# A change to a kernel

A Trainium2 kernel in raw Bass. Each change is traced through the code before it is run; then its result is given, and at the end why.

## The inputs

From the reference program:

~~~python
kernel_name = 'mk_decoder_postln_d1_seqx_r4_0e3bf9'
~~~

The reference program's inputs, by name, type and shape:

~~~text
x: float32 [8, 112, 512]
ctx_512: float32 [8, 375, 128]
L0_attn_wq_down: float32 [384, 512]
L0_attn_wq_up: float32 [2048, 384]
L0_attn_wq_rope: float32 [1024, 384]
L0_attn_q_norm_w: float32 [384]
L0_attn_wkv_down: float32 [128, 512]
L0_attn_kv_norm_w: float32 [128]
L0_attn_wkv_up: float32 [4096, 128]
L0_attn_wk_rope: float32 [64, 512]
L0_attn_wo: float32 [512, 2048]
L0_xattn_Wq: float32 [512, 512]
L0_xattn_Wkv_expand: float32 [1024, 128]
L0_xattn_Wout: float32 [512, 512]
L0_ffn_gate_w: float32 [512, 16]
L0_ffn_gate_b: float32 [16]
L0_ffn_ew1: float32 [16, 512, 128]
L0_ffn_eb1: float32 [16, 128]
L0_ffn_ew2: float32 [16, 128, 512]
L0_ffn_eb2: float32 [16, 512]
L0_ffn_sw1: float32 [2, 512, 2048]
L0_ffn_sb1: float32 [2, 2048]
L0_ffn_sw2: float32 [2, 2048, 512]
L0_ffn_sb2: float32 [2, 512]
~~~

## The kernel

This version passes the check below. Parts that the changes do not touch are left out, as marked.

~~~python
from collections import namedtuple
from contextlib import ExitStack
import concourse.bass as bass
from concourse import mybir
ALU = mybir.AluOpType
ACT = mybir.ActivationFunctionType
AX = mybir.AxisListType.X
F32 = mybir.dt.float32
F32R = mybir.dt.float32r
BF16 = mybir.dt.bfloat16
I32 = mybir.dt.int32
P = 128
B, S, D = 8, 112, 512
CTX = 375
T = B * S
# ... lines 16 to 20 left out
GH = 4
# ... lines 22 to 25 left out
E = 16
# ... lines 27 to 89 left out
_q = [("Q", 1, 0), ("Q", 2, 0), ("Q", 3, 0), ("Q", 0, 1), ("G", 0), ("SB", 0), ("Q", 1, 1)]
# ... lines 91 to 97 left out
_start = {
    0: [("SB", 1), ("G", 1), ("Q", 2, 1), ("SB", 2), ("G", 2), ("B", 0), ("B", 1)],
    1: [("B", 2), ("Q", 3, 1)]}
_fill = {
    **_start,
    2: [("G", 3), (NEXT, "SA", 0), ("G", 4)],
    3: [("G", 5), ("B", 3), (NEXT, "SA", 1), (NEXT, "SA", 2), (NEXT, "E", 0), (NEXT, "O", 0)],
    4: [("W", 0), (NEXT, "A", 0), ("G", 6), (NEXT, "R", 0)],
    5: [("W", 1), (NEXT, "E", 1), ("G", 7)],
# ... lines 107 to 109 left out
    9: [(NEXT, "G", 0), ("W", 5), (NEXT, "SB", 0), (NEXT, "Q", 1, 1), ("W", 6)]}
_pe, _act = [("Z", 2), ("S", 0), ("T", 1), "fill"], [("Z", 2), ("T", 1), ("S", 0), "fill"]
_dve, _pool = [("S", 0), ("T", 1), ("Z", 2), ("N", 0), "fill"], [("N", 0), "fill"]
# ... lines 113 to 116 left out
_last = {**_start, 2: [("G", 3), ("G", 4)], 3: [("B", 3), ("G", 5), ("W", 0)], 4: [("G", 6), ("W", 1)],
         5: [("G", 7), ("W", 2)], 6: [("W", 3)]}
ATT_LAST_PE = [
    ("S", 0), ("SB", 1), ("G", 1), ("Q", 2, 1), ("SB", 2), ("G", 2), ("B", 0), ("B", 1), ("S", 1), ("T", 0), ("B", 2),
    ("Q", 3, 1), ("Z", 0), ("S", 2), ("T", 1), ("G", 3), ("G", 4), ("Z", 1), ("S", 3), ("T", 2), ("B", 3), ("G", 5),
    ("W", 0), ("Z", 2), ("S", 4), ("T", 3), ("G", 6), ("W", 1), ("Z", 3), ("T", 4), ("G", 7), ("S", 5), ("S", 6),
    ("Z", 4), ("W", 2), ("T", 5), ("W", 3), ("S", 7), ("Z", 5), ("T", 6), ("K", 0), ("Z", 6), ("W", 4), ("T", 7),
    ("W", 5), ("Z", 7), ("U1", 0), ("U1", 1), ("U1", 2), ("U1", 3), ("W", 6)]
ATT_LAST_ACT = [
    ("S", 0), ("SB", 1), ("G", 1), ("Q", 2, 1), ("SB", 2), ("G", 2), ("B", 0), ("B", 1), ("T", 0), ("S", 1), ("B", 2),
    ("Q", 3, 1), ("Z", 0), ("T", 1), ("S", 2), ("G", 3), ("G", 4), ("Z", 1), ("T", 2), ("S", 3), ("B", 3), ("G", 5),
    ("W", 0), ("Z", 2), ("T", 3), ("S", 4), ("G", 6), ("W", 1), ("Z", 3), ("T", 4), ("CX",), ("S", 5), ("G", 7),
    ("Z", 4), ("S", 6), ("T", 5), ("L",), ("Z", 5), ("T", 6), ("S", 7), ("K", 0), ("ROOT1", 0), ("Z", 6), ("T", 7),
    ("ROW1", 0), ("ROW1", 1), ("SQRT",), ("Z", 7), ("U1", 0), ("U1", 1), ("ROOT1", 1), ("U1", 2), ("U1", 3),
    ("ROW1", 4), ("ROOT1", 2), ("ROW1", 5)]
ATT_LAST_DVE = [
# ... lines 133 to 139 stand in the diff
ATT_LAST_POOL = [
    ("N", 0), ("N", 1), ("N", 2), ("N", 3), ("KZ",), ("N", 4), ("LK",), ("CX",), ("N", 5), ("N", 6), ("L",), ("N", 7)]
X_DONE = [("K", 0)]
X_PRE_PE = [
    ("U1", 4), ("Q", 0), ("V", 0), ("U1", 5), ("S", 0), ("S", 1), ("U1", 6), ("K", 1), ("V", 1), ("S", 2), ("T", 0),
    ("Q", 1), ("S", 3), ("T", 1), ("Z", 0), ("S", 4), ("T", 2)]
X_PRE_ACT = [
    ("U1", 4), ("Q", 0), ("EXP",), ("V", 0), ("U1", 5), ("S", 0), ("K", 1), ("U1", 6), ("V", 1), ("S", 1), ("T", 0),
    ("S", 2), ("Q", 1), ("T", 1), ("S", 3), ("T", 2)]
X_PRE_DVE = [
    ("Q", 0), ("U1", 4), ("S", 0), ("V", 0), ("S", 1), ("U1", 5), ("N", 0), ("K", 1), ("U1", 6), ("S", 2), ("V", 1),
    ("N", 1), ("T", 0), ("N", 2), ("Q", 1), ("S", 3), ("T", 1), ("S", 4), ("N", 3)]
X_PRE_POOL = [("F", 0), ("N", 0), ("F", 1), ("N", 1), ("N", 2), ("N", 3)]
X_PE = [
# ... lines 154 to 163 left out
X_DVE = [
    ("Z", 1), ("T", 2), ("N", 4), ("S", 5), ("T", 3), ("S", 6), (NEXT, "K", 0), ("N", 5), ("T", 4), (NEXT, "Q", 0),
    ("Z", 3), ("T", 5), ("N", 6), ("S", 7), (NEXT, "S", 0), (NEXT, "V", 0), ("N", 7), ("W", 0), ("Z", 5), ("W", 1),
    ("T", 6), (NEXT, "N", 0), (NEXT, "S", 1), ("T", 7), (NEXT, "K", 1), (NEXT, "Q", 1), (NEXT, "N", 1),
    (NEXT, "S", 2), ("W", 2), ("Z", 7), (NEXT, "T", 0), (NEXT, "N", 2), (NEXT, "T", 1), ("W", 3), (NEXT, "S", 3),
    (NEXT, "S", 4), (NEXT, "V", 1), ("W", 4), (NEXT, "N", 3), ("W", 5), ("W", 6)]
X_POOL = [
    (NEXT, "LK"), ("N", 4), (NEXT, "L"), ("Z", 1), ("N", 5), ("X",), ("Z", 3), ("N", 6), ("N", 7), ("Z", 5),
    (NEXT, "N", 0), (NEXT, "N", 1), (NEXT, "N", 2), ("Z", 7), (NEXT, "N", 3)]
X_LAST_PE = [
# ... lines 174 to 182 left out
X_LAST_DVE = [
    ("N", 4), ("Z", 1), ("T", 2), ("S", 5), ("T", 3), ("S", 6), ("N", 5), ("Z", 3), ("T", 4), ("S", 7), ("N", 6),
    ("W", 0), ("T", 5), ("Z", 4), ("STAT2", 0), ("Z", 5), ("N", 7), ("T", 6), ("W", 1), ("W", 2), ("STAT2", 1),
# ... lines 186 to 189 left out
X_LAST_POOL = [
    ("N", 4), ("X",), ("Z", 1), ("N", 5), ("N", 6), ("Z", 3), ("Z", 4), ("N", 7), ("F", 2), ("Z", 5), ("Z", 6),
    ("F", 3), ("Z", 7)]
class Jobs:
    def __init__(self, first, pre, body, last, kinds, done=()):
# ... lines 195 to 201 left out
        self.first = first
        self.end = first + len(self.pre) + len(self.body) * (NG - 1) + len(self.last)
    def count(self, item, g):
        return self.per[item[0]] * g + self.rank[item] + 1
# ... lines 206 to 209 left out
    def base(self, g):
        return self.first + len(self.pre) + len(self.body) * g
    def place(self, places, item, g, number):
        n = places.index(item)
        if places is self.pre and item in PRE_BANK:
            return Place(PRE_BANK[item] - 6, number + n, None, None)
        if n >= 2 and places[n - 2] not in PRE_BANK:
            dg, prev = group_of(places[n - 2])
        elif places is self.pre:
            return Place(n % 2, number + n, None, None)
# ... lines 220 to 222 left out
        return Place(n % 2, number + n, prev, self.count(prev, g + dg))
Place = namedtuple("Place", "bank number prev prev_count")
AJ = Jobs(0, ATT_PRE, ATT_PE, ATT_LAST_PE, "AEOQGBWK")
XJ = Jobs(AJ.end, X_PRE_PE, X_PE, X_LAST_PE, "QKVW", X_DONE)
def turns(fori, jobs, pre, body, last, step):
    def run(order, places, g, number):
        for i in order:
            dg, item = group_of(i)
            step(item, g + dg, jobs.place(places, i, g, number) if i in places else None)
    run(pre, jobs.pre, 0, jobs.first)
# ... lines 233 to 237 left out
def build(nc, d, rows_in, rows_out, out):
    with ExitStack() as ctx:
        def sb(name, shape, dt=F32, at=ctx):
            return at.enter_context(nc.sbuf_tensor(name, shape, dt))
        def pair(name, shape, at=ctx):
# ... lines 243 to 245 left out
        ps = ctx.enter_context(nc.psum_tensor("ps", [P, 8, 512], F32))
        acc = sb("acc", [P, TT, D])
        ident = sb("ident", [P, P])
        one = sb("one", [P, 1])
        eps = sb("eps", [P, 2])
        warm = sb("warm", [P, 1])
        minus = sb("minus", [P, TT])
        stats = sb("stats", [P, TT, 6])
        mv = sb("mv", [P, TT, 2])
        rstd = sb("rstd", [P, TT])
        stage = sb("stage", [P, A_SIZE])
        ws_hi, ws_lo = pair("ws", [P, GH * D])
# ... lines 258 to 263 stand in the diff
        rowsum = sb("rowsum", [P, 2, GH], at=both)
        rowinv = sb("rowinv", [P, 2, GH], at=both)
        att = ExitStack()
        first = ExitStack()
        xT = sb("xT", [P, KD, T], at=first)
        wd = sb("wd", [P, KD, 768], at=first)
        junk = sb("junk", [P, B, D], BF16, at=first)
        sb("over_ro", [P, 9216 - 8704], at=first)
        xT_hi, xT_lo = pair("xT", [P, KD, T], first)
        wd_hi, wd_lo = pair("wd", [P, KD, 768], first)
        wnorm = sb("wnorm", [P, D], at=first)
        nat = sb("nat", [P, 4, D], at=first)
        ss = sb("ss", [P, B, 2], at=first)
# ... lines 277 to 283 stand in the diff
        ru = sb("ru", [P, 2, HALF], at=att)
        ro_hi, ro_lo = pair("ro", [P, 2, HALF], att)
        qr = sb("qr", [P, GH, T], F32R, att)
        ZT_hi, ZT_lo = pair("ZT", [P, GH, T], att)
        qa_hi, qa_lo = pair("qa", [P, GH, T], att)
        qkT_hi, qkT_lo = pair("qkT", [P, KQ + 1, T], att)
        kvN_hi, kvN_lo = pair("kvN", [P, B, LAT], att)
        kr_hi, kr_lo = pair("kr", [P, T], att)
        tab = sb("tab", [P, 4, S], at=att)
        sT = sb("sT", [P, 2, GH * S], at=att)
# ... lines 294 to 321 left out
        both.close()
# ... lines 323 to 381 left out
        a_free = {k: sem(f"att_{k}_free") for k in "AEOQGBW"}
        x_job_hi = {k: sem(f"x_{k}_hi") for k in "QKV"}
        x_free = {k: sem(f"x_{k}_free") for k in "QKVW"}
        (job_done, sc_done, max_done, exp_done, inv_done, norm_done, pt_done,
         pt_hi, pt_free, z_done, z_hi, z_free, rot_add, rot_hi, rot_lo) = map(sem, (
            "job_done sc_done max_done exp_done inv_done norm_done pt_done pt_hi "
# ... lines 388 to 403 left out
        def heads_apart(j, both):
            for h in range(GH):
                r = slice(DXH * h, DXH * (h + 1))
                at = slice(4, 6) if both else slice(4 + j % 2, 5 + j % 2)
                into = slice(0, 2) if both else slice(j % 2, j % 2 + 1)
# ... lines 409 to 416 left out
        rope_keys = (krt, sT)
# ... lines 418 to 420 left out
        def _(sp):
# ... lines 422 to 426 left out
            for dst, name in ((ident, "ident"), (maskf, "mask"), (wnorm, "wnorm")):
                sp.dma_start(dst[:, :], d[name]).then_inc(c_ld, 16)
# ... lines 429 to 457 left out
            def spread_keys(g, half):
                sp.wait_ge(x_free["K"], XJ.count(("K", half), g))
# ... lines 460 to 467 left out
            sp.wait_ge(a_free["B"], NG * GH)
            sp.dma_start(cx[:, :, :], d["ctxT"][:, :, 0:S]).then_inc(cx_ld, 16)
            sp.wait_ge(kz_set, 1)
            sp.wait_ge(a_free["G"], NG * B)
            for half in range(2):
                for a in range(2):
                    sp.dma_start(f32(kb[:, half, a, :, :, :]).rearrange("p b h s -> p b (h s)"),
                                 f32(kz[:, :]).unsqueeze(1).broadcast_to([P, HB, GH * S])).then_inc(kb_zero[half], 16)
            sp.wait_ge(kb_zero[0], 32)
            spread_keys(0, 0)
            sp.wait_ge(a_free["W"], 1 + NG * TT)
# ... lines 479 to 491 left out
            for dst, name in ((gw[:, :, :], "gw"), (gb[:, :], "gb"),
                              (rev[:, :], "rev"), (e2[:, :], "e2"), (rt_c[:, :], "route")):
                sp.dma_start(dst, d[name]).then_inc(b_ld, 16)
# ... lines 495 to 504 left out
        def _(pool):
            def normalise(base, g, b, per):
                m = base + per * g + b
                p = Pt[0:S, b % 2, :].rearrange("p (h k) -> p h k", h=GH)
                pool.wait_ge(inv_done, m + 1)
                nc.gpsimd.tensor_tensor(p, p, rowinv[0:S, b % 2, :].unsqueeze(2).broadcast_to([S, GH, S]),
                                        ALU.mult).then_inc(norm_done, 1)
            def high(dst, src):
                ones = one[:, :].unsqueeze(1) if len(src.shape) == 3 else one[:, :]
                return nc.gpsimd.tensor_tensor(dst, src, ones.broadcast_to(list(src.shape)), ALU.mult)
            def low(dst, src, hi):
                return nc.gpsimd.tensor_tensor(dst, src, f32(hi), ALU.subtract)
            def split_lk(g):
                cols = slice(X_K, X_O)
# ... lines 519 to 524 stand in the diff
            def low_l(g):
                pool.wait_ge(xl_hi, g + 1)
                low(wx_lo[:, X_Q:X_K], stage[:, X_Q:X_K], wx_hi[:, X_Q:X_K]).then_inc(xl_lo, 1)
            pool.sem_inc(zs_lo, 4)
            pool.sem_inc(rot_lo, 1)
            nc.gpsimd.memset(one[:, :], 1.0).then_inc(one_set, 1)
            nc.gpsimd.memset(eps[:, 0:1], RMS_EPS).then_inc(one_set, 1)
            nc.gpsimd.memset(eps[:, 1:2], LN_EPS).then_inc(one_set, 1)
            pool.wait_ge(one_set, 1)
            def att_step(item, g, at):
                kind, j = item[0], item[-1]
                if kind == "O":
                    for k in "EO":
                        pool.wait_ge(a_free[k], AJ.count((k, j), g))
                    nc.gpsimd.tensor_tensor(rt[:, 0, :], rt[:, 0, :], ru[:, 0, :], ALU.subtract)
                    nc.gpsimd.tensor_tensor(rt[:, 1, :], rt[:, 1, :], ru[:, 1, :], ALU.add)\
                      .then_inc(rot_add, 1)
                elif kind == "KR":
# ... lines 543 to 545 left out
                    nc.gpsimd.tensor_tensor(rot[:, 0, :], rot[:, 0, :], rot[:, 1, :], ALU.add).then_inc(kr_rot, 1)
                    pool.wait_ge(kr_rot, j + 1)
                    nc.gpsimd.tensor_tensor(kr_hi[:, cols], rot[:, 0, :], one[:, :].broadcast_to([P, HALF]),
# ... lines 549 to 552 left out
                elif kind == "R":
                    pool.wait_ge(rot_hi, 2 * g + j + 1)
                    pool.wait_ge(pack_ld[1 - j], 16 + 256 * (g + j))
                    if not isinstance(g, int):
                        pool.wait_ge(sc_done, B * g - B + HB * (j + 1))
                    nc.gpsimd.tensor_tensor(ro_lo[:, :, :], rt[:, :, :], f32(ro_hi[:, :, :]),
                                            ALU.subtract).then_inc(rot_lo, 1)
                elif kind == "N":
# ... lines 561 to 572 left out
            pool.wait_ge(a_free["W"], 1 + NG * TT)
            def first_weights(q):
                s, cols = q // 2, slice(D * (q % 2), D * (q % 2) + D)
                dst = slice(D * q, D * q + D)
                pool.wait_ge(f_ld[s], 16)
                high(ws_hi[:, dst], w1f[:, s, cols]).then_inc(fw0_hi, 1)
# ... lines 579 to 581 left out
                low(ws_lo[:, dst], w1f[:, s, cols], ws_hi[:, dst]).then_inc(fw0_lo, 1)
            def split_z(g, j):
                first = j if alone(g, j) else j - 1
# ... lines 585 to 587 left out
                src = zf[:, j // 2 % 2, first % 2:j % 2 + 1, :]
                cols = slice(first * S, (j + 1) * S)
                hi, lo = (x[:, cols].rearrange("p (b s) -> p b s", s=S) for x in (zx_hi, zx_lo))
                high(hi, src).then_inc(zs_hi, j + 1 - first)
                pool.wait_ge(zs_hi, done)
                low(lo, src, hi).then_inc(zs_lo, j + 1 - first)
            def x_step(item, g, at):
                kind, j = item[0], item[-1]
                if kind == "N":
# ... lines 597 to 608 left out
            turns(pool.Fori, XJ, X_PRE_POOL, X_POOL, X_LAST_POOL, x_step)
# ... lines 610 to 613 left out
            def gather(dst, table, index):
                return pool.indirect_dma_start(dst, None, table, bass.IndirectOffsetOnAxis(ap=index, axis=0))
# ... lines 616 to 654 left out
        def _(act):
            def copy(dst, src, **kw):
                return nc.scalar.activation(dst, src, ACT.Copy, **kw)
# ... lines 658 to 662 left out
            for k in range(KD):
                act.wait_ge(w_ld[k], 16)
                copy(wd_hi[:, k, 0:D], wd[:, k, 0:D]).then_inc(in_hi, 1)
                act.wait_ge(x_ld[k], 16)
                copy(xT_hi[:, k, 0:HALF], xT[:, k, 0:HALF]).then_inc(in_hi, 1)
            act.wait_ge(x2_ld, 16)
            copy(xT_hi[:, :, HALF:T], xT[:, :, HALF:T]).then_inc(in_hi, 1)
            act.wait_ge(wk_ld, 16)
            copy(wd_hi[:, :, D:768], wd[:, :, D:768]).then_inc(in_hi, 1)
            act.wait_ge(c_ld, 64)
            copy(identb[0:S, :], ident[0:S, 0:S])
            copy(maskb[0:S, :], maskf[0:S, :]).then_inc(const_done, 1)
# ... lines 675 to 685 left out
            def values(b):
                act.wait_ge(nat_done, b + 1)
                copy(kvN_hi[0:S, b, :], nat[0:S, b % 4, QR:QR + LAT]).then_inc(kvn_hi, 1)
# ... lines 689 to 691 left out
            for lo, hi in A_PIECES:
                copy(wa_hi[:, lo:hi], stage[:, lo:hi]).then_inc(a_hi, 1)
# ... lines 694 to 706 left out
            def split_l(g):
                act.wait_ge(xl_ld, 16 * g + 16)
                copy(wx_hi[:, X_Q:X_K], stage[:, X_Q:X_K]).then_inc(xl_hi, 1)
            def turned(i, t, dst):
                act.wait_ge(lt_done, TT * i + t + 1)
                copy(dst[:, :, t * P:(t + 1) * P],
# ... lines 713 to 721 left out
            def transposed(m, b):
                act.wait_ge(pt_done, m + 1)
                copy(PT_hi[0:S, b % 2, :], ps[0:S, 2 + b % 2, 0:GH * S]).then_inc(pt_hi, 1)
            def att_step(item, g, at):
                kind, j = item[0], item[-1] if len(item) < 3 else item[1]
                if kind in ("A", "Q", "B"):
                    act.wait_ge(job_done, at.number + 1)
                    bank = ps[:, 6 + at.bank, :]
                    if kind == "A":
                        ins = copy(wa_hi[:, A_UP + j * D:A_UP + (j + 1) * D], bank, scale=ATT_SCALE)
                    elif kind == "B":
                        ins = copy(ws_hi[:, j * D:(j + 1) * D], bank)
                    else:
                        ins = copy(qa_hi[:, j, item[2] * HALF:(item[2] + 1) * HALF], bank[:, 0:HALF])
                    ins.then_inc(a_job_hi[kind], 1)
                elif kind == "LAT":
                    act.wait_ge(tr_done, j + 1)
                    copy(qkT_hi[:, :, j * S:(j + 1) * S],
                         ps[:, j, 0:4 * S].rearrange("p (c s) -> p c s", c=4)).then_inc(tr_hi, 1)
                elif kind == "RMS":
# ... lines 742 to 750 stand in the diff
                    copy(ro_hi[:, :, :], rt[:, :, :]).then_inc(rot_hi, 1)
                elif kind == "SA":
                    lo, hi = A_PIECES[j]
                    act.wait_ge(st_ld, 32 * g + 16)
                    copy(wa_hi[:, lo:hi], stage[:, lo:hi]).then_inc(a_hi, 1)
                elif kind == "SB":
                    if j == 0:
                        act.wait_ge(st_ld, 32 * g + 32)
                        act.wait_ge(a_free["A"], AJ.count(("A", KQ - 1), g))
                    elif j == 1:
                        act.wait_ge(job_done, AJ.base(g))
                    copy(part_b(j, wa_hi, ws_hi), stage[:, slice(*B_PIECES[j])]).then_inc(bw_hi, 1)
# ... lines 763 to 766 left out
                elif kind == "Z":
                    act.wait_ge(z_done, B * g + j + 1)
                    copy(ZT_hi[:, :, j * S:(j + 1) * S],
                         ps[:, 4 + j % 2, 0:GH * S].rearrange("p (h s) -> p h s", h=GH))\
                        .then_inc(z_hi, 1)
                elif kind == "CX":
                    act.wait_ge(a_free["B"], NG * GH)
                    act.wait_ge(cx_ld, 16)
                    copy(cx_hi[:, :, :], cx[:, :, :]).then_inc(cxs_hi, 1)
# ... lines 776 to 787 left out
            def x_step(item, g, at):
                kind, j = item[0], item[-1]
                m = NG * B + B * g
                if kind in ("Q", "K", "V"):
                    act.wait_ge(job_done, at.number + 1)
                    bank = ps[:, 6 + at.bank, :]
                    if kind == "Q":
                        ins = copy(qx_hi[:, j * HALF:(j + 1) * HALF], bank[:, 0:HALF], scale=X_SCALE)
                    elif kind == "V":
                        ins = copy(vN_hi[0:S, HB * j:HB * j + HB, :],
                                   bank[0:S, :].rearrange("p (b v) -> p b v", b=HB))
                    else:
                        act.wait_ge(kb_ld[j], 16 + 64 * g)
                        ins = copy(kx[:, j, 0, :], bank[:, 0:HALF])
# ... lines 802 to 806 left out
                elif kind == "Z" and (j % 2 or alone(g, j)):
                    act.wait_ge(z_done, m + j + 1)
                    act.wait_ge(zs_lo, B * g + j + 1)
                    for h, dst, src in heads_apart(j, not alone(g, j)):
                        if h < 2:
                            ins = copy(dst, src)
# ... lines 813 to 815 left out
                elif kind == "X":
                    act.wait_ge(xo_ld, 16 * g + 16)
                    act.wait_ge(x_free["W"], 1 + TT * g)
                    copy(wx_hi[:, X_O:X_SIZE], stage[:, X_O:X_SIZE]).then_inc(xo_hi, 1)
# ... lines 820 to 844 left out
            def split_chunk(c, dst):
                act.wait_ge(f_ld[c % 2], 16 * (c // 2 + 1))
                copy(dst.rearrange("p j n -> p (j n)"), stage[:, (c % 2) * ROW:(c % 2) * ROW + CHUNK])\
                    .then_inc(fw_hi, 1)
            def block_step(kind, i):
                r = i % 2
                if kind == "T":
# ... lines 852 to 854 left out
                    copy(xg[:, r, :, 0, :], ps[:, 5, :].rearrange("p (k s) -> p k s", k=KD)).then_inc(xg_hi, 1)
                elif kind == "W":
# ... lines 857 to 859 left out
                    copy(wg_hi[:, r, :], wg[:, r, 0:CHUNK]).then_inc(rw_hi, 1)
# ... lines 861 to 867 left out
                elif kind == "Y":
# ... lines 869 to 871 left out
                    copy(yb[:, r, :], ps[:, 7, :]).then_inc(yb_copied, 1)
            w1_hi = ws_hi[:, :].rearrange("p (j n) -> p j n", j=FG)
            def unit_step(n, k):
# ... lines 875 to 877 left out
                if (n, k) == (0, 1):
                    act.wait_ge(b_ld, 80)
                    copy(gw_hl[:, :, 0:E], gw[:, :, :]).then_inc(g_hi, 1)
                    copy(e2s[:, :], e2[:, :]).then_inc(e_hi, 1)
                    copy(trib[:, :], rt_c[:, R_TRI:R_TRI + P]).then_inc(g_hi, 1)
# ... lines 883 to 890 left out
                elif (n, k) == (1, 9):
                    act.wait_ge(g_tr, 1)
                    copy(cTs[:, 0:4 * P], ps[0:3 * BIAS, 6, :]).then_inc(e_hi, 1)
                    copy(cTs[:, 4 * P:T], ps[0:3 * BIAS, 7, 0:T - 4 * P]).then_inc(e_hi, 1)
# ... lines 895 to 897 left out
            turns(act.Fori, XJ, X_PRE_ACT, X_ACT, X_LAST_ACT, x_step)
# ... lines 899 to 905 left out
        def _(dve):
            def low(dst, src, hi, **kw):
                return nc.vector.tensor_tensor(dst, src, f32(hi), ALU.subtract)
            def low_scaled(dst, src, hi, scale):
                return nc.vector.scalar_tensor_tensor(dst, src, scale, f32(hi), ALU.mult, ALU.subtract)
            for s_, n in ((pt_free, 2), (z_free, 2), (fw_lo, 4), (h_lo_done, 4),
                          (y_free, 2), (a_free["W"], 1), (x_free["W"], 1)):
# ... lines 913 to 948 left out
            def table(i):
                return tab[:, i, :].unsqueeze(1).broadcast_to([P, HB, S])
            def batches(ap):
                return ap.rearrange("p (b s) -> p b s", b=HB)
            def row_max(m, b):
                dve.wait_ge(sc_done, m + 1)
# ... lines 955 to 964 left out
            def add_output(at, t, free):
                dve.wait_ge(job_done, at.number + 1)
                dve.wait_ge(acc_ld, 16)
                nc.vector.tensor_tensor(acc[:, t, :], ps[:, 6 + at.bank, :], acc[:, t, :], ALU.add)\
# ... lines 969 to 991 left out
            def turned(i, t, dst, hi):
                dve.wait_ge(lt_hi, TT * i + t + 1)
                cols = slice(t * P, (t + 1) * P)
                low(dst[:, :, cols], ps[:, TURN_BANK[i][t], :].rearrange("p (c s) -> p c s", c=KD),
                    hi[:, :, cols]).then_inc(lt_lo, 1)
            def att_step(item, g, at):
                kind, j = item[0], item[-1] if len(item) < 3 else item[1]
                m = B * g + j if kind in ("S", "N", "T", "Z") else None
                if kind in ("A", "Q", "B"):
                    dve.wait_ge(a_job_hi[kind], AJ.count(item, g))
# ... lines 1002 to 1011 left out
                    ins.then_inc(a_free[kind], 1)
                elif kind in "EO":
                    dst = rt if kind == "E" else ru
                    tabs = (0, 1) if kind == "E" else (1, 0)
                    dve.wait_ge(job_done, at.number + 1)
                    if kind == "E":
                        dve.wait_ge(rot_lo, 2 * g + j + 1)
                    for i in range(2):
                        ins = nc.vector.tensor_tensor(batches(dst[:, i, :]),
                                                      batches(ps[:, 6 + at.bank, 0:HALF]),
                                                      table(tabs[i]), ALU.mult)
                    ins.then_inc(a_free[kind], 1)
# ... lines 1024 to 1035 left out
                    for s in range(2):
                        dve.wait_ge(kr_done, 2 * j + s + 1)
                        ins = nc.vector.tensor_tensor(batches(rope_keys[j][:, s, :]),
                                                      batches(ps[:, 2 * j + s, 0:HALF]), table(2 + s), ALU.mult)
                    ins.then_inc(kr_mul, 1)
                elif kind == "SA":
                    lo, hi = A_PIECES[j]
                    dve.wait_ge(a_hi, len(A_PIECES) * g + j + 1)
                    low(wa_lo[:, lo:hi], stage[:, lo:hi], wa_hi[:, lo:hi]).then_inc(a_lo, 1)
                elif kind == "SB":
# ... lines 1046 to 1051 stand in the diff
                    row_inverse(m, j)
                elif kind == "T":
                    transposed(m, j)
                elif kind == "Z":
                    dve.wait_ge(z_hi, m + 1)
                    cols = slice(j * S, (j + 1) * S)
                    low(ZT_lo[:, :, cols], ps[:, 4 + j % 2, 0:GH * S].rearrange("p (h s) -> p h s", h=GH),
                        ZT_hi[:, :, cols]).then_inc(z_free, 1)
                elif kind == "W":
                    add_output(at, j, a_free["W"])
                    if isinstance(g, int):
                        tile_stats(0, j, a_free)
# ... lines 1064 to 1073 left out
            def x_step(item, g, at):
                kind, j = item[0], item[-1]
                m = NG * B + B * g
                if kind in ("Q", "K", "V"):
                    dve.wait_ge(x_job_hi[kind], XJ.count(item, g))
# ... lines 1079 to 1088 left out
                    ins.then_inc(x_free[kind], 1)
                elif kind == "S":
                    row_max(m + j, j)
                elif kind == "N":
# ... lines 1093 to 1095 left out
                elif kind == "Z" and (j % 2 or alone(g, j)):
                    dve.wait_ge(z_done, m + j + 1)
                    dve.wait_ge(zs_lo, B * g + j + 1)
                    for h, dst, src in heads_apart(j, not alone(g, j)):
                        if h >= 2:
                            ins = nc.vector.tensor_copy(dst, src)
                    ins.then_inc(z_free, 1 if alone(g, j) else 2)
                elif kind == "W":
                    add_output(at, j, x_free["W"])
                elif kind == "STAT2":
                    tile_stats(1, j, x_free)
# ... lines 1107 to 1123 left out
            def wide(ap):
                return ap.unsqueeze(2).broadcast_to([P, TT, E])
            def per_expert(ap):
                return ap[:, :].unsqueeze(1).broadcast_to([P, TT, E])
# ... lines 1128 to 1130 left out
            def shifted_logits():
                dve.wait_ge(g_done, 1)
                parts = ps[:, 7, 0:TT * 2 * E].rearrange("p (t a e) -> p t a e", t=TT, a=2)
                then(V.tensor_tensor(logits[:, :, :], parts[:, :, 0, :], per_expert(gb), ALU.add))
                then(V.tensor_tensor(logits[:, :, :], parts[:, :, 1, :], logits[:, :, :], ALU.add))
                then(V.tensor_reduce(g1[:, 0, :], logits[:, :, :], AX, ALU.max))
                then(V.tensor_tensor(soft[:, :, :], logits[:, :, :], wide(g1[:, 0, :]), ALU.subtract))
            def gates():
                dve.wait_ge(g_exp, 1)
                then(V.tensor_reduce(g1[:, 1, :], soft[:, :, :], AX, ALU.add))
# ... lines 1141 to 1148 left out
            def second_left():
                then(V.scalar_tensor_tensor(rest[:, :, :], sel1[:, :, :], -4.0, soft[:, :, :],
                                            ALU.mult, ALU.add))
            def mixture():
                then(V.tensor_tensor(both_[:, :, :], sel1[:, :, :], sel2[:, :, :], ALU.add))
                then(V.tensor_copy(bothb[:, :, :], both_[:, :, :]))
                thrice = [P, TT, 3, E]
                V.tensor_tensor(mix3[:, :, :, 0:E], both_[:, :, :].unsqueeze(2).broadcast_to(thrice),
                                soft[:, :, :].unsqueeze(2).broadcast_to(thrice), ALU.mult).then_inc(g_mix, 1)
            def tokens_before():
                dve.wait_ge(e_one, 4)
                for t in range(TT):
                    ins = V.tensor_tensor(cumb[:, t + 1, :], cumb[:, t, :], bothb[:, t, :], ALU.add)
                    ins.then_inc(cum_done, 1)
                    dve.wait_ge(cum_done, t + 1)
            def block_ends():
                dve.wait_ge(rank_done, 1)
                thr = rt_c[:, R_THR:R_THR + TT].unsqueeze(1).broadcast_to([P, E, TT])
                below = rt_c[:, R_LT:R_LT + E * E].rearrange("p (a b) -> p a b", a=E)
                total = ps[:, 5, TT * E:(TT + 1) * E].unsqueeze(2).broadcast_to([P, E, TT])
                then(V.tensor_tensor(cmp_e[:, :, 0:TT], total, thr, ALU.is_gt))
                then(V.tensor_reduce(nb_e, cmp_e[:, :, 0:TT], AX, ALU.add))
                then(V.tensor_tensor(cmp_e[:, :, :], below, nb_e.unsqueeze(1).broadcast_to([P, E, E]), ALU.mult))
                then(V.tensor_reduce(base_e, cmp_e[:, :, :], AX, ALU.add))
                then(V.tensor_tensor(end_e, base_e, nb_e, ALU.add))
            def slots():
                rank = ps[:, 5, 0:TT * E].rearrange("p (t e) -> p t e", t=TT)
                then(V.scalar_tensor_tensor(rest[:, :, :], base_e.unsqueeze(1).broadcast_to([P, TT, E]), float(P),
                                            rank, ALU.mult, ALU.add))
                then(V.tensor_tensor(eq1[:, :, :], rest[:, :, :], sel1[:, :, :], ALU.mult))
                then(V.tensor_tensor(eq2[:, :, :], rest[:, :, :], sel2[:, :, :], ALU.mult))
                then(V.tensor_reduce(sl[:, 0, :], eq1[:, :, :], AX, ALU.add))
                then(V.tensor_reduce(sl[:, 1, :], eq2[:, :, :], AX, ALU.add))
                V.tensor_copy(sl_i[:, :, :], sl[:, :, :]).then_inc(slot_done, 1)
            def block_experts():
                block_n = rt_c[:, R_BLK:R_BLK + NBLK].unsqueeze(2).broadcast_to([P, NBLK, E])
                then(V.tensor_tensor(cmp_b[:, :, :], end_e.unsqueeze(1).broadcast_to([P, NBLK, E]), block_n,
                                     ALU.is_le))
                then(V.tensor_reduce(eb[:, 0, :], cmp_b[:, :, :], AX, ALU.add))
                then(V.tensor_scalar(eb[:, 1, :], eb[:, 0, :], float(E - 1), float(P), ALU.min, ALU.mult))
                V.tensor_scalar(ix_i[:, :], eb[:, 1, :], rt_c[:, R_PART:R_PART + 1], None, ALU.add)\
# ... lines 1190 to 1195 left out
            def down_tile(n, t):
# ... lines 1197 to 1200 left out
                V.tensor_tensor(acc2[:, t, :], ps[:, 3 + m % 2, :], (acc2 if n else acc)[:, t, :], ALU.add)\
                    .then_inc(y_free, 1)
            def split_chunk(c, dst, hi):
                dve.wait_ge(fw_hi, c - 1)
                low(dst.rearrange("p j n -> p (j n)"), stage[:, (c % 2) * ROW:(c % 2) * ROW + CHUNK],
                    hi.rearrange("p j n -> p (j n)")).then_inc(fw_lo, 1)
            def block_step(kind, i):
# ... lines 1208 to 1216 left out
                elif kind == "H":
                    dve.wait_ge(hu_done, i + 1)
                    dve.wait_ge(rw_lo, i + 1)
                    V.tensor_reduce(hs[:, r, :], ps[:, 6, 0:2 * P].rearrange("p (a s) -> p s a", a=2), AX, ALU.add)\
# ... lines 1221 to 1234 left out
            def unit_step(n, k):
# ... lines 1236 to 1286 left out
                for c, t in combined(n, k):
# ... lines 1288 to 1292 left out
                    V.scalar_tensor_tensor(acc2[:, t, :], yg[:, m % 4, :], pk[:, c, t:t + 1], acc2[:, t, :],
                                           ALU.mult, ALU.add).then_inc(added, 1)
            turns(dve.Fori, AJ, ATT_PRE_DVE, ATT_DVE, ATT_LAST_DVE, att_step)
            turns(dve.Fori, XJ, X_PRE_DVE, X_DVE, X_LAST_DVE, x_step)
# ... lines 1297 to 1300 left out
        def _(pe):
            mm = nc.tensor.matmul
            def product(dst, terms, start=True, stop=True):
                ops = [p for w, x in terms for p in three(w, x)]
                for i, (w, x) in enumerate(ops):
                    ins = mm(dst, w, x, start=start and i == 0, stop=stop and i == len(ops) - 1,
                             skip_group_check=not (start and stop))
# ... lines 1308 to 1313 left out
            for i, (arrived, n) in enumerate(((in_hi, 2), (in_lo, 1), (in_lo, 2))):
                pe.wait_ge(arrived, n)
                for b in range(HB):
                    mm(ps[0:S, b, :], *down_terms(b, 0)[i], start=i == 0, stop=False, skip_group_check=True)
            for r in range(2):
                for k in range(0 if r else 1, KD):
                    pe.wait_ge(in_lo, 2 * k + 2 if r == 0 else 2 * KD + 1)
                    for b in range(HB * r, HB * r + HB):
                        for i, (w, x) in enumerate(down_terms(b, k)):
                            ins = mm(ps[0:S, b, :], w, x, start=k == 0 and i == 0,
                                     stop=k == KD - 1 and i == 2, skip_group_check=True)
# ... lines 1325 to 1332 left out
            def rope_key(half):
                pe.wait_ge(in_lo, 2 * KD + 2)
                for s in range(2):
                    bank = 2 * half + s
                    if half:
                        pe.wait_ge(a_free["A"], AJ.count(("A", s), 0))
                    else:
                        pe.wait_ge(tr_lo, s + 1)
                    cols = slice(half * HALF, (half + 1) * HALF)
                    product(ps[:, bank, 0:HALF],
                            [(two((wd_hi, wd_lo), slice(None), k, slice(D + P * s, D + P * s + P)),
                              two((xT_hi, xT_lo), slice(None), k, cols)) for k in range(KD)])\
                        .then_inc(kr_done, 1)
            def heads(ap):
                return ap.rearrange("p (h s) -> p h s", h=GH)
            def mask(dst, w, x):
                mm(heads(dst), w[0:S, :], x[0:S, :].unsqueeze(1).broadcast_to([S, GH, S]), start=True,
                   stop=False, skip_group_check=True)
            def transposes(m, b):
                pe.wait_ge(norm_done, m + 1)
                pe.wait_ge(pt_free, m + 1)
                for h in range(GH):
                    ins = nc.tensor.transpose(ps[0:S, 2 + b % 2, h * S:(h + 1) * S],
                                              Pt[0:S, b % 2, h * S:(h + 1) * S], ident[0:S, 0:S])
                ins.then_inc(pt_done, 1)
            def weigh(m, b, w):
                pe.wait_ge(pt_free, m + 3)
                pe.wait_ge(z_free, m + 1)
                product(ps[:, 4 + b % 2, 0:GH * S],
                        [(w, two((PT_hi, PT_lo), slice(0, S), b % 2, slice(None)))]).then_inc(z_done, 1)
            def bank_free(free, at):
# ... lines 1364 to 1381 left out
            def att_step(item, g, at):
                kind, j = item[0], item[-1] if len(item) < 3 else item[1]
                if at:
                    bank_free(dict(a_free, K=x_free["K"]), at)
                    if item in AJ.body:
                        before = AJ.first_after(AJ.body, item)
                        if before:
                            pe.wait_ge(a_free[before[0]], AJ.count(before, 0))
                    bank = ps[:, 6 + at.bank, :]
                if kind == "K":
                    x_job(kind, j, 0, bank).then_inc(job_done, 1)
# ... lines 1393 to 1417 left out
                elif kind == "Q":
                    pe.wait_ge(a_free["A"], AJ.count(("A", KQ - 1), g))
# ... lines 1420 to 1428 left out
                                          two(ws, slice(None), slice(j * D, (j + 1) * D)))])
                elif kind == "W":
                    pe.wait_ge(z_free, 2 + B * g + last_batch(j) + 1)
                    pe.wait_ge(a_free["B"], AJ.count(("B", GH - 1), g))
                    ins = product(bank, [(two((ZT_hi, ZT_lo), slice(None), h, slice(j * P, (j + 1) * P)),
                                          two(ws, slice(None), slice(h * D, (h + 1) * D)))
                                         for h in range(GH)])
                elif kind == "G":
                    if isinstance(g, int) and g == 0 and j == 0:
                        keys_ready()
# ... lines 1439 to 1451 stand in the diff
                    pe.wait_ge(exp_done, B * g + j + 1)
                    pe.wait_ge(a_free["G"], AJ.count(("G", j), g))
                    for h in range(GH):
                        ins = nc.tensor.transpose(ps[0:S, j % 2, h * S:(h + 1) * S],
                                                  sT[0:S, j % 2, h * S:(h + 1) * S], ident[0:S, 0:S])
                    ins.then_inc(sc_done, 1)
                elif kind == "T":
                    transposes(B * g + j, j)
                elif kind == "Z":
                    weigh(B * g + j, j, two((kvN_hi, kvN_lo), slice(0, S), j, slice(None)))
# ... lines 1462 to 1491 left out
            def x_step(item, g, at):
                kind, j = item[0], item[-1]
                m = NG * B + B * g
                if at:
                    bank_free(x_free, at)
                    if isinstance(g, int) and g == 0 and item in XJ.pre[:2]:
                        before = AJ.first_after(XJ.pre, item)
                        pe.wait_ge(a_free["W"], AJ.count(before, NG - 1) + 1)
                    elif (NEXT,) + item in XJ.body[:2]:
                        before = XJ.first_after(XJ.body, (NEXT,) + item)
                        pe.wait_ge(x_free[before[0]], XJ.count(before, 0))
                    x_job(kind, j, g, ps[:, 6 + at.bank, :]).then_inc(job_done, 1)
                elif kind == "S":
# ... lines 1505 to 1511 stand in the diff
                        ins = mm(ps[0:S, j % 2, 0:GH * S], w, x, start=False, stop=i == 2,
                                 skip_group_check=True)
                    ins.then_inc(sc_done, 1)
                elif kind == "T":
                    if isinstance(g, int) and g == 0 and j == 1:
                        pe.wait_ge(lt_lo, TT)
                    transposes(m + j, j)
                elif kind == "Z":
                    pe.wait_ge(z_hi, m + j - 1)
                    pe.wait_ge(x_free["V"], XJ.count(("V", j // HB), g))
                    weigh(m + j, j, two((vN_hi, vN_lo), slice(0, S), j, slice(None)))
                elif kind == "U1":
                    turn(0, j)
                elif kind == "U2":
                    turn(1, j)
                elif kind == "FF":
                    unit_step(0, j)
            def logits(half):
                pe.wait_ge(g_lo, 1)
                if half == 0:
                    pe.wait_ge(z_hi, 2 * NG * B)
                    pe.wait_ge(z_free, 2 + 2 * NG * B)
                    pe.wait_ge(x_free["W"], 1 + NG * TT)
                for k in range(KD):
                    x = two((x2T_hi, x2T_lo), slice(None), k, slice(half * HALF, (half + 1) * HALF))
                    for i, part in enumerate(x):
                        ins = mm(ps[0:2 * E, 5 + half, 0:HALF], gw_hl[:, k, :], part, start=k == 0 and i == 0,
# ... lines 1539 to 1546 left out
            def ranks():
# ... lines 1548 to 1550 left out
                mm(ps[:, 5, 0:(TT + 1) * E], onesb[:, :], cumb[:, :, :].rearrange("p t e -> p (t e)"),
                   start=True, stop=False, skip_group_check=True)
                mm(ps[:, 5, 0:TT * E], trib[:, :], bothb[:, :, :].rearrange("p t e -> p (t e)"),
                   start=False, stop=True, skip_group_check=True).then_inc(rank_done, 1)
# ... lines 1555 to 1577 left out
            def down_part(n, t):
                m = TT * n + t
                tok = slice(t * P, (t + 1) * P)
                dst = ps[:, 3 + m % 2, :]
                biases = n == NF - 1
                pe.wait_ge(y_free, m + 1)
                if biases:
                    mm(dst, cTs[:, tok], e2s[:, :], start=True, stop=False, skip_group_check=True)
                product(dst, [(two((h_hi, h_lo), slice(None), j, tok),
# ... lines 1587 to 1595 left out
            def block_step(kind, i):
# ... lines 1597 to 1605 left out
                elif kind == "H":
# ... lines 1607 to 1610 left out
                    for k in range(KD):
                        cols = slice(k * P, (k + 1) * P)
                        mm(ps[:, 6, 0:2 * P], wg_hi[:, r, cols], xg[:, r, k, :, :].rearrange("p a s -> p (a s)"),
                           start=k == 0, stop=False, skip_group_check=True)
                        ins = mm(ps[:, 6, 0:P], wg_lo[:, r, cols], xg[:, r, k, 0, :], start=False,
                                 stop=k == KD - 1, skip_group_check=True)
# ... lines 1617 to 1639 left out
            turns(pe.Fori, XJ, X_PRE_PE, X_PE, X_LAST_PE, x_step)
# ... lines 1641 to 1643 left out
def layouts(inputs):
    import numpy as np
    def a(name):
        return np.asarray(inputs[name])
# ... lines 1648 to 1654 left out
    down = np.concatenate([a("L0_attn_wq_down"), a("L0_attn_wkv_down"), x1, x2, x1, x2, x2, x1, x2, x1])
    o["wdown"] = down.T.reshape(KD, P, 768).transpose(1, 0, 2)
    o["wnorm"] = np.broadcast_to(np.concatenate([a("L0_attn_q_norm_w"), a("L0_attn_kv_norm_w")]), (P, D))
# ... lines 1658 to 1662 left out
    o["wa"] = np.concatenate([flat(rope), flat(up), flat(kv[0])], axis=2)
    o["wb"] = np.concatenate([flat(kv[1]), flat(wo)], axis=2)
# ... lines 1665 to 1667 left out
    o["wx"] = np.concatenate([flat(wq), flat(wk), flat(wv), flat(wout)], axis=2)
# ... lines 1669 to 1671 left out
    none = np.zeros((HT // 2, P, 2), np.float32)
    b1 = a("L0_ffn_sb1").reshape(HT // 2, 2, P).transpose(0, 2, 1)
    w1 = np.concatenate([pairs(w1s), b1], axis=2)
    w2 = np.concatenate([pairs(a("L0_ffn_sw2").reshape(32, P, D)), none], axis=2)
# ... lines 1676 to 1680 left out
    o["wf"] = np.stack(order)
    b1e = a("L0_ffn_eb1")[:, :, None]
    o["wtab"] = np.concatenate([w1e, a("L0_ffn_ew2"), b1e, np.zeros_like(b1e)], axis=2).reshape(E * P, ROW)
    o["gw"] = a("L0_ffn_gate_w").reshape(KD, P, E).transpose(1, 0, 2)
    o["gb"] = np.broadcast_to(a("L0_ffn_gate_b"), (P, E))
    e2 = np.concatenate([a("L0_ffn_eb2"), a("L0_ffn_sb2"), np.zeros((BIAS - E - 2, D), np.float32)])
    o["e2"] = np.tile(e2, (3, 1))
    f = np.float32
    inv = (f(1.0) / f(10000.0) ** (np.arange(0, DR, 2, dtype=f) / f(DR))).astype(f)
    ang = np.outer(np.arange(S, dtype=f), inv).astype(f)
    c, s = np.tile(np.cos(ang).T, (4, 1)), np.tile(np.sin(ang).T, (4, 1))
# ... lines 1692 to 1698 stand in the diff
    o["route"] = np.concatenate([part[:, None] < part[None, :], np.broadcast_to(row, (P, row.size)),
                                 part[:, None]], axis=1).astype(f)
    o["zeros"] = np.zeros((P, D), f)
    o["rev"] = np.broadcast_to((E - np.arange(E)).astype(f), (P, E))
    return {k: np.ascontiguousarray(v) for k, v in o.items()}
def kernel(**inputs):
    import concourse.bacc as bacc
    from concourse.bass_utils import run_bass_kernel_spmd
    nc = bacc.Bacc("TRN2", target_bir_lowering=False, num_devices=1)
    arrays = layouts(inputs)
# ... lines 1709 to 1715 left out
~~~

## The check

Each version is built for the chip and then run in the instruction-level simulator with its race detector on. The run must end, and the outputs must be finite and agree with the reference within bounds. A version can fail by a data race, a semaphore race, a deadlock, NaN or inf, wrong values, a read of memory that it has not written, or a refusal by the build. The simulator fills memory that was never written with NaN and refuses most reads of bytes that still belong to an earlier tile. The race detector takes semaphore waits and drains, with what follows from them, as order. Queue order serves between TensorE's matmuls and transposes, except in the row-tile case below; on another engine it does not order a compute instruction's write after an earlier compute instruction's read, whatever the distance. It also counts as data races, when nothing orders them, two engines on one PSUM bank and 32-partition quadrant, reads included; two matmuls from different row tiles of one tiling mode into one bank and quadrant; and two Pool instructions in which different Q7 cores both read or both write the same 16 partitions, the cores being counted from each operand's start partition. A wait on an engine's compute instruction covers its earlier compute instructions. Most reads of SBUF or PSUM bytes last written under another tensor's name are refused, padding included.

## Change 1, to the kernel above

~~~diff
--- before.py
+++ after.py
@@ -133,7 +133,7 @@
     ("S", 0), ("N", 0), ("SB", 1), ("G", 1), ("Q", 2, 1), ("SB", 2), ("G", 2), ("B", 0), ("B", 1), ("S", 1), ("T", 0),
     ("N", 1), ("B", 2), ("Q", 3, 1), ("Z", 0), ("S", 2), ("T", 1), ("N", 2), ("G", 3), ("G", 4), ("Z", 1), ("S", 3),
     ("T", 2), ("N", 3), ("B", 3), ("G", 5), ("W", 0), ("Z", 2), ("S", 4), ("T", 3), ("N", 4), ("G", 6), ("W", 1),
-    ("Z", 3), ("T", 4), ("S", 5), ("N", 5), ("Z", 4), ("S", 6), ("W", 2), ("N", 6), ("T", 5), ("W", 3), ("S", 7),
+    ("Z", 3), ("T", 4), ("S", 5), ("G", 7), ("N", 5), ("Z", 4), ("S", 6), ("W", 2), ("N", 6), ("T", 5), ("W", 3), ("S", 7),
     ("T", 6), ("Z", 5), ("VAR1", 0), ("N", 7), ("K", 0), ("ROOT1", 0), ("Z", 6), ("ROW1", 2), ("W", 4), ("T", 7),
     ("ROW1", 3), ("W", 5), ("Z", 7), ("VAR1", 1), ("U1", 0), ("U1", 1), ("U1", 2), ("ROOT1", 1), ("U1", 3), ("W", 6),
     ("VAR1", 2), ("ROOT1", 2), ("ROW1", 6)]
@@ -258,6 +258,7 @@
         both = ctx.enter_context(ExitStack())
         identb = sb("identb", [P, S], BF16, at=both)
         maskb = sb("maskb", [P, S], BF16, at=both)
+        maskf = sb("maskf", [P, S], at=both)
         Pt = sb("Pt", [P, 2, GH * S], at=both)
         PT_hi, PT_lo = pair("PT", [P, 2, GH * S], both)
         negmax = sb("negmax", [P, 2, GH], at=both)
@@ -277,7 +278,6 @@
         ss_root = sb("ss_root", [P, B, 2], at=first)
         rinv = sb("rinv", [P, B, 2], at=first)
         krt = sb("krt", [P, 2, HALF], at=first)
-        maskf = sb("maskf", [P, S], at=first)
         first.close()
         wa_hi, wa_lo = pair("wa", [P, A_SIZE], att)
         rt = sb("rt", [P, 2, HALF], at=att)
@@ -519,6 +519,8 @@
                 pool.wait_ge(xl_ld, 16 * g + 16)
                 if isinstance(g, int):
                     pool.wait_ge(a_free["B"], NG * GH)
+                else:
+                    pool.wait_ge(x_free["V"], XJ.count(("V", 1), g - 1))
                 high(wx_hi[:, cols], stage[:, cols]).then_inc(xk_hi, 1)
                 pool.wait_ge(xk_hi, g + 1)
                 low(wx_lo[:, cols], stage[:, cols], wx_hi[:, cols]).then_inc(xk_lo, 1)
@@ -742,9 +744,6 @@
                     squares(j)
                 elif kind == "VAL":
                     values(j)
-                elif kind == "G":
-                    act.wait_ge(job_done, at.number + 1)
-                    copy(sT[0:S, j % 2, :], ps[0:S, 6 + at.bank, 0:GH * S]).then_inc(a_free["G"], 1)
                 elif kind == "R":
                     act.wait_ge(rot_add, 2 * g + j + 1)
                     act.wait_ge(pack_ld[1 - j], 16 + 256 * (g + j))
@@ -1046,6 +1045,12 @@
                     dve.wait_ge(bw_hi, len(B_PIECES) * g + j + 1)
                     low(part_b(j, wa_lo, ws_lo), stage[:, slice(*B_PIECES[j])],
                         part_b(j, wa_hi, ws_hi)).then_inc(bw_lo, 1)
+                elif kind == "G":
+                    dve.wait_ge(job_done, at.number + 1)
+                    nc.vector.tensor_tensor(sT[0:S, j % 2, :].rearrange("p (h s) -> p h s", h=GH),
+                                            ps[0:S, 6 + at.bank, 0:GH * S].rearrange("p (h s) -> p h s", h=GH),
+                                            maskf[0:S, :].unsqueeze(1).broadcast_to([S, GH, S]), ALU.add)\
+                        .then_inc(a_free["G"], 1)
                 elif kind == "S":
                     row_max(m, j)
                 elif kind == "N":
@@ -1439,13 +1444,11 @@
                     pe.wait_ge(a_free["Q"], AJ.count(("Q", GH - 1, j // HB), g))
                     pe.wait_ge(pack_ld[j // HB], 16 + 256 * (g + 1))
                     tok = slice(j * S, (j + 1) * S)
-                    mask(bank[0:S, 0:GH * S], maskb, identb)
                     ops = three(two((qkT_hi, qkT_lo), slice(None), KQ, tok),
                                 two((qa_hi, qa_lo), slice(None), slice(None), tok))
                     ops += tuple((k[:, tok], qr[:, :, tok]) for k in (kr_hi, kr_lo))
                     for i, (w, x) in enumerate(ops):
-                        ins = mm(heads(bank[0:S, 0:GH * S]), w, x, start=False, stop=i == len(ops) - 1,
-                                 skip_group_check=True)
+                        ins = mm(heads(bank[0:S, 0:GH * S]), w, x, start=i == 0, stop=i == len(ops) - 1)
                 if at:
                     ins.then_inc(job_done, 1)
                 if kind == "S":
@@ -1505,7 +1508,7 @@
                     pe.wait_ge(exp_done, m + j + 1)
                     pe.wait_ge(kb_ld[j // HB], 16 + 64 * (g + 1))
                     pe.wait_ge(x_free["Q"], XJ.count(("Q", j // HB), g))
-                    mask(ps[0:S, j % 2, 0:GH * S], identb, maskb)
+                    mask(ps[0:S, j % 2, 0:GH * S], maskb, identb)
                     keys = tuple(kb[:, j // HB, a, j % HB, :, :].rearrange("p h s -> p (h s)") for a in range(2))
                     ops = three(two((qx_hi, qx_lo), slice(None), slice(j * S, (j + 1) * S)), keys)
                     for i, (w, x) in enumerate(ops):
@@ -1692,7 +1695,7 @@
     sign = np.repeat(np.array([-1, 1, -1, 1], f), 32)[:, None]
     o["tab"] = np.stack([c * f(ATT_SCALE), s * f(ATT_SCALE), c, s * sign], axis=1)
     o["ident"] = np.eye(P, dtype=f)
-    o["mask"] = np.where(np.arange(P)[:, None] < np.arange(S), f(-3.0e38), f(0))
+    o["mask"] = np.where(np.arange(P)[:, None] > np.arange(S), f(-3.0e38), f(0))
     part = np.arange(P)
     row = np.concatenate([P * np.arange(TT), (np.arange(E)[None, :] < np.arange(E)[:, None]).ravel(),
                           np.arange(NBLK)])
~~~

### Trace

1. The hunks in order.
   - ATT_LAST_DVE gains ("G", 7) after ("S", 5).
   - `maskf` ([P, S] F32, 112·4 = 448 bytes per partition) moves from the `first` stack to the `both` stack, before `Pt`.
   - `split_lk` gains a Pool wait on `x_free["V"]` for a symbolic g.
   - The ACT "G" branch goes, with its `job_done` wait and `a_free["G"]` increment.
   - A DVE "G" branch reads bank 6 or 7 and `maskf`, writes `sT`, and increments `a_free["G"]`.
   - PE "G" loses the mask matmul; its five products become one group with `start=i == 0`, without `skip_group_check`.
   - Cross-attention `mask` swaps its operands.
   - The host mask changes from p < s to p > s.

2. Mask direction. `mask` yields out[i, h, s] = sum over k of w[k, i]·x[k, s].
   - Old G used (maskb, identb), giving mask[s, i], which is -3e38 where s < i. Here i is the key, since the stationary operand is `qkT` at `tok`, and s is the query, since the moving operand is `qa`.
   - New G adds `maskf[0:S, :]` with partition i = key and column s = query. The host value is -3e38 where i > s: the same set.
   - Old cross S used (identb, maskb), giving mask[i, s], which is -3e38 where i < s. New (maskb, identb) gives mask[s, i], which is -3e38 where s > i. That is the same set.
   - Example: i = 3, s = 5 is kept in G and masked in cross S, before and after.
   - -3e38 plus a score that is small beside it stays finite in fp32, and the diagonal is kept, so each row has a finite maximum.

3. Operands of the DVE G. The input `ps[0:S, 6 + at.bank, 0:448]` is PSUM. The second input `maskf` is SBUF with a zero step over h. The output is F32 `sT` in SBUF. All start at partition 0 and have shape [112, 4, 112]. The Trainium skill's PSUM page allows a VectorE instruction one PSUM tensor input, and there is one. Legal.

4. The PE group. Op 0 now carries start, and the output AP is identical for all five products. The PSUM page says a `first_mm` matmul clears the bits of the bank on the quadrants written. M = 112 touches all four quadrants, and every later op names the same columns, so each adds to op 0's data. `product` already issues closed groups under the same check (`skip_group_check=not (start and stop)`), and start and stop both occur here. `bank_free` still stands before the first matmul.

5. Is `maskf` loaded, and under that name, when DVE reads it? SP writes it by `sp.dma_start(dst[:, :], d[name]).then_inc(c_ld, 16)`. ACT runs `act.wait_ge(c_ld, 64)` before all its Q work. DVE Q waits `a_job_hi["Q"]`, and PE G waits `a_free["Q"]` from DVE. So the load precedes G0 through that chain. As `maskf` now sits in `both`, no `att` tensor can take its bytes; in `first` it would have been covered after `first.close()`.

6. Does G overwrite `sT[j % 2]` while PE still transposes from it? The last reader is PE S(j-2), ending in `sc_done`. DVE S(j-2) waits through `row_max`: `dve.wait_ge(sc_done, m + 1)`. So it is enough that DVE G(j) follows DVE S(j-2).
   - Loop body: fill 0 has G1 and G2 after S0; fill 2 has G3 and G4 after S2; fill 3 has G5 after S3; fill 4 has G6; fill 5 has G7 after S5; fill 9 has the next G0 after S7.
   - Last group: S0 then G1, G2; S2 then G3, G4; S3 then G5; S4 then G6; S5 then the added G7. All hold.
   - For G0 of group 0, `sT` was `rope_keys[1]`, read by Pool to make `kr_hi`. PE G0 calls `keys_ready()` and reads `kr_hi` and `kr_lo`; its body is left out, but PE cannot safely read those without Pool's KR being done, and DVE waits `job_done` of G0.

7. Deadlock from G7's place? PE runs T4, G7, S5, S6, Z4, W2. G7's place two back is G6, freed by DVE earlier. DVE S5 waits for PE S5, which needs `a_free["G"]` at G5 and earlier exps only. DVE then does G7. PE W2 has G7 two places back and needs that increment; DVE reaches G7 before its own W2. PE S7 needs G7, and DVE S7 comes later. No cycle. T4 on PE needs N4, and DVE N4 stands before G6. Without the insertion W2 would hang, so the added item is needed.

8. Is G0 in DVE's prologue? `_q` contains ("G", 0), and fill 9 contains (NEXT, "G", 0), in a table whose `fill` appears in `_dve`. The lines that build ATT_PRE_DVE and expand `fill` are left out; nothing printed drops G there.

9. What the removed ACT wait ordered.
   - SB2 on ACT followed G1, but Q(2, 1) lies between and waits a later `job_done`.
   - SA 0 in fill 2 writes `wa_hi`; Q(3, 1) in fill 1 waited `job_done` after the readers E, O, A and Q.
   - B and A wait for their own jobs; Z waits `z_done`.
   - In the last group, L writes `wx_hi` after T5, whose `pt_done` wait follows PE G7. CX stood before G7 already.
   - SP waits `a_free["G"]` at NG * B before zeroing `kb`. That increment now comes from DVE after G7's `job_done`, and so covers all G reads and DVE's earlier `tab` reads. ACT's earlier outputs were consumed by PE before G7.
   - `a_free["G"]` has one incrementing engine, DVE, so no mixed increments.

10. The Pool wait. In X_POOL, (NEXT, "LK") calls with g + 1, so the wait is the count of V1 for group g. V1 of group 0 is in X_PRE_DVE; later ones are (NEXT, "V", 1) in the previous trip. It is always issued earlier, so no hang, and it only adds order before `wx_hi` and `wx_lo` are overwritten. Only DVE increments `x_free["V"]`.

11. PSUM conflicts. DVE reads bank 6 + `at.bank` after `job_done`. The next writer of that bank waits `a_free["G"]`. ACT no longer touches the bank for G.

12. Space. `both` grows by 448 bytes, and `first` and `att` shift equally. Tensors allocated after `both.close()` keep their addresses; their lines are left out, as are the sizes for a total.

13. Weighing: no printed line gives a fault. The riskiest new access is the DVE write of `sT`, closed by `dve.wait_ge(sc_done, m + 1)` in an earlier S. What remains open is the hidden overlays and hidden schedule builders. The forecast is that the version passes.

Verdict before the run: it passes the check (chance of passing: 80 in 100).

### Result

The version passed the check. It also gave the right result on a Trainium2 chip.

## Why change 1 passed

A near version produced NaN or inf:

~~~text
NonfiniteError: unnamed has 24864 nonfinite elements, 49.55357142857143%
~~~

From that version to this one (the hunks that bear on the fault; 7 others are left out):

~~~diff
--- before.py
+++ after.py
@@ -1347,6 +1352,6 @@
                 return ap.rearrange("p (h s) -> p h s", h=GH)
             def mask(dst, w, x):
-                return mm(heads(dst), w[0:S, :], x[0:S, :].unsqueeze(1).broadcast_to([S, GH, S]), start=False,
-                          stop=True, skip_group_check=True)
+                mm(heads(dst), w[0:S, :], x[0:S, :].unsqueeze(1).broadcast_to([S, GH, S]), start=True,
+                   stop=False, skip_group_check=True)
             def transposes(m, b):
                 pe.wait_ge(norm_done, m + 1)
@@ -1440,11 +1445,9 @@
                     pe.wait_ge(pack_ld[j // HB], 16 + 256 * (g + 1))
                     tok = slice(j * S, (j + 1) * S)
-                    mask(bank[0:S, 0:GH * S], maskb, identb)
                     ops = three(two((qkT_hi, qkT_lo), slice(None), KQ, tok),
                                 two((qa_hi, qa_lo), slice(None), slice(None), tok))
                     ops += tuple((k[:, tok], qr[:, :, tok]) for k in (kr_hi, kr_lo))
                     for i, (w, x) in enumerate(ops):
-                        ins = mm(heads(bank[0:S, 0:GH * S]), w, x, start=False, stop=i == len(ops) - 1,
-                                 skip_group_check=True)
+                        ins = mm(heads(bank[0:S, 0:GH * S]), w, x, start=i == 0, stop=i == len(ops) - 1)
                 if at:
                     ins.then_inc(job_done, 1)
@@ -1506,9 +1509,11 @@
                     pe.wait_ge(kb_ld[j // HB], 16 + 64 * (g + 1))
                     pe.wait_ge(x_free["Q"], XJ.count(("Q", j // HB), g))
+                    mask(ps[0:S, j % 2, 0:GH * S], maskb, identb)
                     keys = tuple(kb[:, j // HB, a, j % HB, :, :].rearrange("p h s -> p (h s)") for a in range(2))
                     ops = three(two((qx_hi, qx_lo), slice(None), slice(j * S, (j + 1) * S)), keys)
                     for i, (w, x) in enumerate(ops):
-                        mm(ps[0:S, j % 2, 0:GH * S], w, x, start=i == 0, stop=False, skip_group_check=True)
-                    mask(ps[0:S, j % 2, 0:GH * S], identb, maskb).then_inc(sc_done, 1)
+                        ins = mm(ps[0:S, j % 2, 0:GH * S], w, x, start=False, stop=i == 2,
+                                 skip_group_check=True)
+                    ins.then_inc(sc_done, 1)
                 elif kind == "T":
                     if isinstance(g, int) and g == 0 and j == 1:
~~~

The change could most easily have broken in the self-attention score bank. `mask(bank[0:S, 0:GH * S], maskb, identb)` opened the accumulation there, and its removal leaves the first product to do it. `start=i == 0` on that product keeps it right. By the PSUM skill page, a `first_mm` matmul clears the bank's bits on the quadrants written and overwrites; without it, a matmul adds wherever the bit is set.

In the near version `mask` had `start=False` and every G product had `start=False`, so no G matmul opened a group. In `ATT_LAST_PE` places two apart share a bank, such as G1, Q(2, 1), G2, so a later G can add onto an earlier G's result. Two masks of -3.0e38 sum to -6e38, beyond fp32, giving -inf. The count fits: 4 heads × 112·111/2 = 24864, and 24864 / (112·448) = 49.553571…%, exactly the strictly masked triangle. The message does not name the tensor or the pair, so the pair is not shown.

Cross-attention was sound in the near version: its first product had `start=i == 0`. Now `mask` with `start=True` opens that group. The version also gave the right result on a chip.

The trace in hindsight. Step 4 decided it: op 0 carries start, so stale scores are overwritten. Step 7 is false at "PE W2 has G7 two places back": the places run W1, G7, W2, W3, so W2 has W1 two back and W3 has G7. Hence "Without the insertion W2 would hang" is false too: W2 has no such wait, and W3 would be the first to stop (not run). No cycle arises, since DVE's G7 precedes its W2 and W3. Step 9 is false at "ACT's earlier outputs were consumed by PE before G7": in `ATT_LAST_ACT` T4 stands before G7, and PE reads its `PT_hi` only in Z4, which follows G7 in `ATT_LAST_PE`. Step 8, the `keys_ready()` point in step 6, and step 12's claim about tensors after `both.close()` rested on left-out lines. The result settles the open space and schedule doubts for this version.

To carry over. When the matmul that opens a PSUM accumulation is removed or moved, check that the first remaining matmul into that bank carries `start=True`; otherwise it adds onto what an earlier job left there wherever the bit is set.
